# A change to a kernel

A Trainium2 kernel in raw Bass. Each change is traced through the code before it is run; then its result is given, and at the end why.

## The inputs

From the reference program:

~~~python
kernel_name = 'mk_xattn_ffn_d2_seqx_r4_8c0225'
~~~

The reference program's inputs, by name, type and shape:

~~~text
x: float32 [8, 256, 512]
ctx_512: float32 [8, 256, 128]
L0_xattn_Wq: float32 [512, 512]
L0_xattn_Wkv_expand: float32 [1024, 128]
L0_xattn_Wout: float32 [512, 512]
L0_ffn_W1: float32 [2048, 512]
L0_ffn_W2: float32 [512, 2048]
L1_xattn_Wq: float32 [2048, 512]
L1_xattn_w_kc_q: float32 [16, 128, 384]
L1_xattn_w_kc_kv: float32 [16, 128, 128]
L1_xattn_W_qr: float32 [16, 384, 64]
L1_xattn_W_kr: float32 [16, 128, 64]
L1_xattn_Wo: float32 [512, 2048]
L1_ffn_router_w: float32 [8, 512]
L1_ffn_down_w: float32 [8, 16, 512]
L1_ffn_up_w: float32 [8, 512, 16]
~~~

## The kernel

This version passes the check below. Parts that the changes do not touch are left out, as marked.

~~~python
from contextlib import ExitStack
import concourse.bass as bass
from concourse import mybir
F32 = mybir.dt.float32
# ... lines 5 to 10 stand in the diff
P = 128
B, S, D = 8, 256, 512
TPB = S // P
TILES = B * TPB
DC = D // P
CTX = 128
DMA = 16
EPS = 1e-5
H0, HD0 = 16, 32
GROUPS = H0 // 4
F = 2048
FC = F // P
MAGIC = 1.5 * 2.0 ** 23
H1, R1 = 16, 64
PAIRS = H1 // 2
E, EI = 8, 16
G = E * EI
def products(pe, out, pairs, start=True, stop=True):
    last = None
    for n, (lh, ll, rh, rl) in enumerate(pairs):
        pe.matmul(out, ll, rh, start=start and n == 0, stop=False)
        pe.matmul(out, lh, rl, start=False, stop=False)
        last = pe.matmul(out, lh, rh, start=False, stop=stop and n == len(pairs) - 1)
    return last
def f32(ap):
    return ap.bitcast(F32)
class Memory:
    def __init__(self, nc, phase):
        self.nc, self.phase, self.stack = nc, phase, ExitStack()
    def __enter__(self):
        self.stack.__enter__()
        return self
    def __exit__(self, *a):
        return self.stack.__exit__(*a)
    def sb(self, name, shape, dt=F32):
        return self.stack.enter_context(self.nc.sbuf_tensor(f"{self.phase}_{name}", shape, dt))
    def ps(self, name, shape, dt=F32):
        return self.stack.enter_context(self.nc.psum_tensor(f"{self.phase}_{name}", shape, dt))
    def sem(self, name):
        return self.stack.enter_context(self.nc.semaphore(f"{self.phase}_{name}"))
    def block(self):
        return self.nc.Block()
class Store:
    UNIT = 4 * 1024
    def __init__(self, nc, memory, units):
        self.nc, self.offset = nc, -(-nc.sbuf_base // 32) * 32
        memory.sb("store", [P, units * self.UNIT // 4])
    def place(self, name, start, shape, dt=F32):
        return self.nc.alloc_sbuf_tensor_at(name, shape, dt, offset=self.offset + start * self.UNIT)[:]
def tile_stats(dve, x_tile, stats, mean_var):
    dve.bn_stats(stats, x_tile)
    dve.drain()
    return dve.bn_aggr(mean_var, stats)
def inverse_deviations(nc, phase, mv, rstd, loads=(), scale=1.0):
    with Memory(nc, phase) as m:
# ... lines 66 to 69 left out
        with m.block() as block:
            @block.sync
            def _(sp):
                for dst, src, arrived in loads:
                    sp.dma_start(dst, src).then_inc(arrived, DMA)
# ... lines 75 to 88 left out
            def _(act):
                act.wait_ge(var_ready, 1)
                act.activation(dev[:, :], var[:, :], ACT.Sqrt).then_inc(dev_ready, 1)
CH = 4
ACT_POS, DVE_POS = 4, 8
SUM_ACT, SUM_DVE, SIGN_AT = (4, 17), (10, 36), (9, 23)
def quantise_at(i, j):
    return 20 + j if i == 0 else 47 + j if j < 2 else 48 + j
def pool_deviations(pool, mv, rstd, var, sq, power, tiles, scale=1.0):
    pool.tensor_scalar(var[:, :], mv[:, tiles, 1], EPS, None, ALU.add)
    pool.drain()
    pool.tensor_tensor(rstd[:, tiles], var[:, :], power[:, :], ALU.pow)
    pool.drain()
    pool.tensor_tensor(sq[:, :], rstd[:, tiles], rstd[:, tiles], ALU.mult)
    pool.drain()
    pool.tensor_tensor(sq[:, :], sq[:, :], var[:, :], ALU.mult)
    pool.drain()
    pool.tensor_scalar(sq[:, :], sq[:, :], -0.5 * scale, 1.5 * scale, ALU.mult, ALU.add)
    pool.drain()
    pool.tensor_tensor(rstd[:, tiles], rstd[:, tiles], sq[:, :], ALU.mult)
    return pool.drain()
STEPS0 = [["S0", "lnt0+", "pv2'", "T3'", "proj0"],
          ["S1", "pv3'", "proj1", "out0'", "T0"],
          ["S2", "v0", "out1'", "pv0", "proj2", "T1"],
          ["S3", "lnt1+", "v1", "pv1", "proj3", "T2"]]
BEGIN0 = ["lnt0", "lnt1", "proj0", "proj1"]
FIRST0 = [["S0", "proj2'", "proj3'", "lnt0~", "lnt1~", "v0'", "v1'"],
          ["S1", "proj0", "proj1", "T0"],
          ["S2", "v0", "pv0", "proj2", "T1"],
          ["S3", "lnt0+", "lnt1+", "v1", "pv1", "proj3", "T2"]]
END0 = ["pv2'", "T3'", "pv3'", "xt0", "out0'", "out1'"]
MEANS0 = {(2, 1): ["S1", "pv3'", "proj1", "out0'", "mean0", "T0"], (5, 2): ["S2", "v0", "out1'", "pv0", "mean1", "proj2", "T1"]}
BANKS0 = 4
def steps_of_layer0():
    for x in BEGIN0:
        yield x.rstrip("0123"), 0, int(x[-1])
    for b in range(B + 1):
        slots = [END0] if b == B else FIRST0 if b == 0 else STEPS0
        for n, slot in enumerate(slots):
            for x in MEANS0.get((b, n), slot):
                kind, i = x.rstrip("'~+0123"), int(x.strip("'~+")[-1])
                own = b + (1 if kind in ("proj", "v") or "~" in x else 0) + (2 if "+" in x else 0) - (1 if "'" in x else 0)
                if kind == "xt":
                    own = 0
                if not 0 <= own < B:
                    continue
                if kind == "mean":
                    own = 0
                for part in (("TY", "TZ", "TX") if kind == "T" else (kind,)):
                    yield part, own, i
def layer0_attention(nc, io, X, mv, rstd, ident, identb, store, w1, w2, w_mean, early):
    SCALE = float(HD0) ** -0.5
    with Memory(nc, "a") as m:
# ... lines 142 to 156 stand in the diff
        w_raw = [store.place(f"w{i + 1}_raw", 0, [P, CH * F]) for i in range(2)]
        w_src = (io["w1"].rearrange("(c p) n -> p c n", p=P), io["w2"].rearrange("(k c p) n -> k p c n", p=P, k=CH))
        w_in = [[m.sem(f"w{i + 1}_in{k}") for k in range(CH)] for i in range(2)]
        ones, part, total, limit = (m.sb("ones", [P, P]), m.sb("part", [P, 2, 12]), m.sb("total", [P, 2]), m.sb("limit", [P, 2]))
        thrown = store.place("w_thrown", 25, [P, 2 * D], BF16)
        ones_ready, act_summed, w_summed, crossed, limit_ready, signed, quantised, restated = (
            m.sem(n) for n in ("ones_ready", "act_summed", "w_summed", "crossed", "limit_ready", "signed", "quantised", "restated"))
        def quantised_part(i, start, width):
            k, at = start // F, start % F
            flat = w1[:, k, :] if i == 0 else w2[k].rearrange("p c n -> p (c n)")
            return flat[:, at:at + width]
        y = store.place("y0", 26, [P, TPB, D])
        early_xq, early_xqT, early_s1 = early
        early_yr = store.place("early_yr", 27, [P, D])
        early_amax, early_unit, early_scale = (m.sb(n, [P, TPB]) for n in ("early_amax", "early_unit", "early_scale"))
        early_y_ready, early_quant, early_turned = m.sem("early_y_ready"), m.sem("early_quant"), m.sem("early_turned")
        yT_h = m.sb("yT_h0", [P, DC, S], F32R)[:], store.place("a_yT_h1", 19, [P, DC, S], F32R)
        yT_l = m.sb("yT_l0", [P, DC, S], F32R)[:], store.place("a_yT_l1", 20, [P, DC, S], F32R)
        ctx_raw = [m.sb(f"ctx_raw{i}", [P, S]) for i in range(2)]
        cT_h = [m.sb(f"cT_h{i}", [P, S], F32R) for i in range(2)]
        cT_l = [m.sb(f"cT_l{i}", [P, S], F32R) for i in range(2)]
        qk_h, qk_l = m.sb("qk_h", [P, 2, GROUPS, S], F32R), m.sb("qk_l", [P, 2, GROUPS, S], F32R)
        V = [store.place(f"V0_{i}", at, [P, TPB, D]) for i, at in enumerate((27, 18))]
        neg_max, sums, inv = (m.sb(n, [P, 2, 2, 2]) for n in ("neg_max", "sums", "inv"))
        probs = [m.sb(f"probs{i}", [P, 4, 3 * P]) for i in range(2)]
        pT = m.sb("pT", [P, 4, 3 * P])
        c_h, c_l = m.sb("c_h", [P, 4, S], F32R), m.sb("c_l", [P, 4, S], F32R)
        stats = m.sb("stats", [P, TPB, 6])
        s = m.ps("s", [P, 4, D])
        work = [m.ps(f"work{i}", [P, D]) for i in range(BANKS0)]
        ctx_in, ctx_hi, ctx_lo = m.sem("ctx_in"), m.sem("ctx_hi"), m.sem("ctx_lo")
        y_ready, y_turned, y_hi, y_lo = (m.sem(n) for n in ("y_ready", "y_turned", "y_hi", "y_lo"))
        projected, proj_hi, proj_lo = m.sem("projected"), m.sem("proj_hi"), m.sem("proj_lo")
        valued, v_moved = m.sem("valued"), m.sem("v_moved")
        scored, maxed, exped, inverted, normed = (m.sem(n) for n in ("scored", "maxed", "exped", "inverted", "normed"))
        p_turned, k0_copied, k1_copied = m.sem("p_turned"), m.sem("k0_copied"), m.sem("k1_copied")
        weighted, c_hi, c_lo = m.sem("weighted"), m.sem("c_hi"), m.sem("c_lo")
        put_out, added = m.sem("put_out"), m.sem("added")
        steps = [step for step in steps_of_layer0()]
        pieces = [step for step in steps if step[0] != "S"]
        bank_of = {piece: n % BANKS0 for n, piece in enumerate(pieces)}
        held_by = {piece: pieces[n - BANKS0] for n, piece in enumerate(pieces) if n >= BANKS0}
        with m.block() as block:
            @block.sync
            def _(sp):
                x_tiles = io["x"].rearrange("(t p) d -> p t d", p=P)
                wq, wo = (io[name].rearrange("(c p) n -> p c n", p=P) for name in ("wq0", "wo0"))
                def load_x(i):
                    tiles = slice(*loads[i])
                    sp.dma_start(X[:, tiles, :], x_tiles[:, tiles, :]).then_inc(x_in[i], DMA)
                def load_context(b):
                    if b >= 2:
                        sp.wait_ge(ctx_lo, b - 1)
                    sp.dma_start(ctx_raw[b % 2][:, :], io["ctxT"][:, b * S:(b + 1) * S]).then_inc(ctx_in, DMA)
                def load_w2(k):
                    sp.wait_ge(quantised, 4 * (k + 1))
                    sp.dma_start(w_raw[1][:, k * F:(k + 1) * F].rearrange("p (c n) -> p c n", c=FC // CH), w_src[1][k]
                                 ).then_inc(w_in[1][k], DMA)
                load_x(0)
                load_x(1)
                sp.dma_start(ident[:, :], io["ident"]).then_inc(ident_in, DMA)
                for c in range(DC):
                    sp.dma_start(wq_raw[:, c, :], wq[:, c, :]).then_inc(wq_in[c], DMA)
                load_context(0)
# ... lines 221 to 227 stand in the diff
                for i in range(3, len(loads)):
                    load_x(i)
                sp.dma_start(wo_raw, wo).then_inc(wo_in, DMA)
                sp.wait_ge(ctx_in, 2 * DMA)
                load_context(2)
                sp.wait_ge(ctx_in, 3 * DMA)
                load_context(3)
# ... lines 235 to 241 stand in the diff
                for b in range(4, B):
                    sp.wait_ge(ctx_in, b * DMA)
                    load_context(b)
                    if b >= B - 2:
                        load_w2(b - (B - 2))
                load_w2(2)
                load_w2(3)
            @block.tensor
            def _(pe):
                def take_bank(piece):
                    if piece in held_by:
                        kind, b, i = held_by[piece]
                        slot = b * 4 + i
                        if kind == "lnt":
                            pe.wait_ge(y_lo, b * TPB + i + 1)
                        elif kind == "proj":
                            pe.wait_ge(proj_lo, slot + 1)
                        elif kind == "v":
                            pe.wait_ge(v_moved, b * TPB + i + 1)
                        elif kind == "pv":
                            pe.wait_ge(c_lo, slot + 1)
                        elif kind == "out":
                            pe.wait_ge(added, b * TPB + i + 1)
                        elif kind == "mean":
                            pe.wait_ge(limit_ready, i + 1)
                        elif kind == "TX":
                            pe.wait_ge(k1_copied, slot + 1)
                        else:
                            pe.wait_ge(k0_copied, 2 * slot + (1 if kind == "TY" else 2))
                    return work[bank_of[piece]]
                def scores(b, i):
# ... lines 273 to 279 stand in the diff
                        out, tok, keys = slice(t * P, t * P + width), slice(t * P, (t + 1) * P), slice(0, width)
                        for n, (q, k) in enumerate(((qk_l, qk_h), (qk_h, qk_l), (qk_h, qk_h))):
                            for h in range(4):
# ... lines 283 to 291 stand in the diff
                        pe.wait_ge(ident_in, DMA)
                        pe.wait_ge(y0_ready, 1)
                    else:
                        pe.wait_ge(y_ready, (b - 1) * TPB + i + 1)
                    for c in range(DC):
                        last = pe.transpose(out[:, c * P:(c + 1) * P], y[:, i, c * P:(c + 1) * P], ident[:, :])
                    last.then_inc(y_turned, 1)
                def project(b, i, out):
                    h, l, ch, cl = yT_h[b % 2], yT_l[b % 2], cT_h[b % 2], cT_l[b % 2]
                    if i == 0:
                        pe.wait_ge(y_lo, (b + 1) * TPB)
                        if b == 0:
                            pe.wait_ge(wq_lo, DC)
                    cols = slice(i * P, (i + 1) * P)
                    products(pe, out[:, 0:S], [(wq_h[:, c, cols], wq_l[:, c, cols], h[:, c, :], l[:, c, :])
                                               for c in range(DC)])
                    if i == 0:
                        pe.wait_ge(ctx_lo, b + 1)
                        if b == 0:
                            pe.wait_ge(k_lo, 1)
                    products(pe, out[:, S:2 * S], [(wkv_h[:, cols], wkv_l[:, cols], ch[:, :], cl[:, :])]).then_inc(projected, 1)
                def values(b, i, out):
                    pe.wait_ge(ctx_lo, b + 1)
                    if b == 0 and i == 0:
                        pe.wait_ge(v_lo, 1)
                    tok = slice(i * P, (i + 1) * P)
                    products(pe, out[:, :], [(cT_h[b % 2][:, tok], cT_l[b % 2][:, tok], wkv_h[:, D:2 * D], wkv_l[:, D:2 * D])]
                             ).then_inc(valued, 1)
                def turn_probs(kind, b, i, out):
                    slot = b * 4 + i
                    pe.wait_ge(normed, 2 * slot + (1 if kind == "TY" else 2))
                    if kind == "TX":
                        for h in range(4):
                            last = pe.transpose(out[:, h * P:(h + 1) * P], probs[i % 2][:, h, 2 * P:3 * P], ident[:, :])
                    else:
                        for j in range(2):
                            h = j + (2 if kind == "TZ" else 0)
                            for t in range(2):
                                last = pe.transpose(out[:, (2 * j + t) * P:(2 * j + t + 1) * P],
                                                    probs[i % 2][:, h, t * P:(t + 1) * P], ident[:, :])
                    last.then_inc(p_turned, 1)
                def weigh_values(b, i, out):
                    slot = b * 4 + i
                    if i == 0:
                        pe.wait_ge(v_moved, (b + 1) * TPB)
                    pe.wait_ge(k0_copied, 2 * slot + 2)
                    for h in range(4):
                        head, rows = slice((4 * i + h) * HD0, (4 * i + h + 1) * HD0), slice(32 * h, 32 * h + 32)
                        pe.matmul(out[rows, 0:S], V[b % 2][:, 0, head], pT[:, h, 0:S], start=True, stop=False,
                                  tile_position=(0, 32 * h))
                    pe.wait_ge(k1_copied, slot + 1)
                    for h in range(4):
                        head, rows = slice((4 * i + h) * HD0, (4 * i + h + 1) * HD0), slice(32 * h, 32 * h + 32)
                        last = pe.matmul(out[rows, P:S], V[b % 2][:, 1, head], pT[:, h, S:S + P], start=False, stop=True,
                                         tile_position=(0, 32 * h))
                    last.then_inc(weighted, 1)
                def project_out(b, i, out):
# ... lines 349 to 352 left out
                    tok = slice(i * P, (i + 1) * P)
                    products(pe, out[:, :], [(c_h[:, j, tok], c_l[:, j, tok], wo_h[:, j, :], wo_l[:, j, :])
# ... lines 355 to 359 left out
                def turn_early_tokens(out):
                    pe.wait_ge(early_quant, 1)
                    for c in range(DC):
                        last = pe.transpose(out[:, 0:D // 2].bitcast(BF16)[:, c * P:(c + 1) * P], early_xq[0][:, c * P:(c + 1) * P],
                                            identb[:, :])
# ... lines 365 to 387 left out
            def _(act):
# ... lines 389 to 412 left out
                def exponentials(b, i, pair, q):
# ... lines 414 to 418 left out
                    at = slice(q * P, (2 * q + 1) * P)
# ... lines 420 to 464 left out
                for i in range(2):
                    half = slice(i * D, (i + 1) * D)
                    act.wait_ge(wkv_in[i], DMA)
                    act.activation(wkv_h[:, half], wkv_raw[:, half], ACT.Copy).then_inc(wkv_hi, 1)
# ... lines 469 to 512 left out
                    weights_at(b, 2)
                    split_proj(b + 1, 2)
                    copy_probs(b, 1)
                    weights_at(b, 3)
                    if b == 0:
                        split_y(2, 0)
                    split_y(b + 2, 1)
                    exponentials(b, 3, 0, 0)
                    split_c(b, 1)
                    exponentials(b, 3, 0, 1)
                    exponentials(b, 3, 1, 0)
                    exponentials(b, 3, 1, 1)
                    split_proj(b + 1, 3)
                copy_probs(B - 1, 2)
                split_c(B - 1, 2)
                copy_probs(B - 1, 3)
                split_c(B - 1, 3)
                act.wait_ge(early_turned, 1)
                act.activation(early_xqT.rearrange("p c t -> p (c t)"),
                               work[bank_of["xt", 0, 0]][:, 0:D // 2].bitcast(BF16), ACT.Copy)
            @block.gpsimd
            def _(pool):
                def normalise_y(b, i):
                    if not b < B:
                        return
                    pool.wait_ge(y_turned, (b - 1) * TPB + i + 1)
                    tile = b * TPB + i
                    pool.tensor_scalar(y[:, i, :], X[:, tile, :], mv[:, tile, 0:1], rstd[:, tile:tile + 1],
                                       ALU.subtract, ALU.mult).then_inc(y_ready, 1)
                def normalise(b, i):
                    for pair in range(2):
                        pool.wait_ge(inverted, 2 * (b * 4 + i) + pair + 1)
                        for q in range(2):
                            p = probs[i % 2][:, 2 * pair:2 * pair + 2, q * P:(2 * q + 1) * P]
                            last = pool.tensor_tensor(p, p, inv[:, pair, q, :].unsqueeze(2).broadcast_to([P, 2, (q + 1) * P]),
                                                      ALU.mult)
                        last.then_inc(normed, 1)
                def split_wo(c):
                    pool.wait_ge(wo_hi, c + 1)
                    pool.tensor_tensor(wo_l[:, c, :], wo_raw[:, c, :], f32(wo_h[:, c, :]), ALU.subtract).then_inc(wo_lo, 1)
                def deviations(b):
                    pool.wait_ge(measured, b + 1)
                    return pool_deviations(pool, mv, rstd, var, sq, power, slice(b * TPB, b * TPB + TPB), SCALE)
                def early_tokens():
                    pool.wait_ge(y_turned, TILES)
                    for i in range(TPB):
                        pool.tensor_scalar(y[:, i, :], X[:, i, :], mv[:, i, 0:1], rstd[:, i:i + 1], ALU.subtract, ALU.mult
                                           ).then_inc(early_y_ready, 1)
                def feed_forward_deviations(b):
                    pool.wait_ge(restated, b + 1)
                    pool_deviations(pool, mv, rstd, var, sq, power, slice(b * TPB, b * TPB + TPB))
                pool.memset(power[:, :], -0.5)
                pool.memset(ones[:, :], 1.0).then_inc(ones_ready, 1)
                deviations(0).then_inc(rstd0_ready, 1)
# ... lines 567 to 575 stand in the diff
                normalise_y(1, 0)
                normalise_y(1, 1)
                for b in range(B):
                    normalise(b, 0)
                    if b == 0:
                        deviations(2)
                        normalise_y(2, 0)
                        normalise_y(2, 1)
                    normalise(b, 1)
                    if b == 0:
                        for c in range(DC):
                            split_wo(c)
                    if b + 3 < B:
                        deviations(b + 3)
                    if b > 0:
                        normalise_y(b + 3, 0)
                    normalise(b, 2)
                    if b > 0:
                        normalise_y(b + 3, 1)
                    if b == B - 1:
                        early_tokens()
                    normalise(b, 3)
                    if b == 0:
                        normalise_y(3, 0)
                        normalise_y(3, 1)
                    else:
                        feed_forward_deviations(b - 1)
            @block.vector
            def _(dve):
                def split_context(b):
                    if not b < B:
                        return
                    dve.wait_ge(ctx_hi, b + 1)
                    dve.tensor_tensor(cT_l[b % 2][:, :], ctx_raw[b % 2][:, :], f32(cT_h[b % 2][:, :]), ALU.subtract).then_inc(ctx_lo, 1)
                def split_y(b, i):
                    if not b < B:
                        return
                    dve.wait_ge(y_hi, b * TPB + i + 1)
                    tok, out = slice(i * P, (i + 1) * P), work[bank_of["lnt", b, i]]
                    dve.tensor_tensor(yT_l[b % 2][:, :, tok], out[:, :].rearrange("p (c t) -> p c t", c=DC),
                                      f32(yT_h[b % 2][:, :, tok]), ALU.subtract).then_inc(y_lo, 1)
                def split_proj(b, i):
                    if not 0 <= b < B:
                        return
                    dve.wait_ge(proj_hi, b * 4 + i + 1)
                    out = work[bank_of["proj", b, i]]
                    dve.tensor_tensor(qk_l[:, :, i, :], out[:, :].rearrange("p (a t) -> p a t", a=2), f32(qk_h[:, :, i, :]),
                                      ALU.subtract).then_inc(proj_lo, 1)
                def maxima(b, i, pair):
                    if pair == 0:
                        dve.wait_ge(scored, b * 4 + i + 1)
                    for q in range(2):
                        last = dve.tensor_reduce(neg_max[:, pair, q, :], s[:, 2 * pair:2 * pair + 2, q * P:(2 * q + 1) * P],
# ... lines 629 to 724 left out
                dve.tensor_tensor(wkv_l[:, 0:D], wkv_raw[:, 0:D], f32(wkv_h[:, 0:D]), ALU.subtract).then_inc(k_lo, 1)
# ... lines 726 to 810 left out
                def quantise_early_tokens(i):
                    one = slice(i, i + 1)
# ... lines 813 to 832 left out
def layer0_feed_forward(nc, io, X, mv, rstd, identb, w1, w2, mean, early, ahead, ahead_in):
    with Memory(nc, "b") as m:
# ... lines 835 to 863 left out
        with m.block() as block:
            @block.sync
            def _(sp):
                wq, kcq, wqr, kckv = ahead
                sp.dma_start(kcq, io["kcq"].rearrange("h (c p) k -> p h c k", p=P)).then_inc(ahead_in, DMA)
                sp.dma_start(wqr, io["wqr"].rearrange("h (c p) r -> p h c r", p=P)).then_inc(ahead_in, DMA)
                sp.dma_start(wq, io["wq1"].rearrange("(h k) d -> k h d", k=P)).then_inc(ahead_in, DMA)
                sp.dma_start(kckv, io["kckv"].rearrange("h k d -> k h d")).then_inc(ahead_in, DMA)
            @block.tensor
            def _(pe):
                def step(t, par):
                    if has(t, 0):
                        pe.wait_ge(h_quant, t + 1)
                        after(pe, h_copied, 2 * t)
                        for c in range(FC):
                            last = pe.transpose(hT[:, c, :], hq[:, c * P:(c + 1) * P], identb[:, :])
# ... lines 880 to 901 left out
                    if has(t, 3):
# ... lines 903 to 905 left out
                        for c in range(DC):
                            last = pe.transpose(xT[:, c, :], rounded[:, c * P:(c + 1) * P], identb[:, :])
# ... lines 908 to 910 left out
            def _(act):
                def step(t, par):
# ... lines 913 to 922 left out
                    if has(t, 2):
                        for n in range(2):
                            act.wait_ge(upped, 2 * t + n + 5)
                            cols = slice(n * F // 2, (n + 1) * F // 2)
# ... lines 927 to 933 left out
            def _(pool):
                pool.memset(power[:, :], -0.5)
                for t in range(EARLY, TILES):
                    if t == TILES // 2:
                        pool.wait_ge(remeasured, 1)
                        pool_deviations(pool, mv, rstd, var, sq, power, slice(TILES - TPB, TILES))
# ... lines 940 to 1001 left out
def score_weights(nc, A_h, A_l, ahead, ahead_in, ident, loads, kr, kr_h, kr_l, kr_in, tokens_and_context):
    with Memory(nc, "cw") as w:
# ... lines 1004 to 1013 left out
        with w.block() as block:
            @block.sync
            def _(sp):
                for dst, src, arrived in loads[0]:
                    sp.dma_start(dst, src).then_inc(arrived, DMA)
                sp.wait_ge(midT_made, 2)
                for dst, src, arrived in loads[1]:
                    sp.dma_start(dst, src).then_inc(arrived, DMA)
# ... lines 1022 to 1025 left out
            def _(pe):
                pe.wait_ge(ahead_in, 4 * DMA)
                for p in range(PAIRS):
                    out = banks[p // PB][:, p % PB * P:(p % PB + 1) * P]
                    for c in range(3):
                        for i in range(2):
                            last = pe.matmul(out[i * R1:(i + 1) * R1, :], wqr[:, 2 * p + i, c, :], kcq[:, 2 * p + i, c, :],
                                             start=c == 0, stop=c == 2, tile_position=(0, i * R1))
                    if p % PB == PB - 1:
                        last.then_inc(midT_made, 1)
                for g in range(2):
                    pe.wait_ge(midT_moved, g + 1)
                    for p in range(g * PB, (g + 1) * PB):
                        last = pe.transpose(turned[g][:, p % PB * P:(p % PB + 1) * P], midT[:, p, :], ident[:, :])
                    last.then_inc(mid_made, 1)
                def turn_weight(n):
# ... lines 1042 to 1045 left out
                    for p in range(g * PB, (g + 1) * PB):
                        last = pe.transpose(turned[n % 4][:, p % PB * P:(p % PB + 1) * P], AT[:, p, c * P:(c + 1) * P],
                                            ident[:, :])
                    last.then_inc(A_made, 1)
                for p in range(PAIRS):
# ... lines 1051 to 1053 left out
                    for i in range(2):
                        last = pe.matmul(banks[2 + p % 2][i * R1:(i + 1) * R1, :], mid[:, 2 * p + i, :], wq[:, 2 * p + i, :],
                                         start=True, stop=True, tile_position=(0, i * R1))
# ... lines 1057 to 1085 left out
            def _(dve):
                for n in range(2 * DC):
                    cols = slice(n // DC * D, (n // DC + 1) * D)
# ... lines 1089 to 1093 left out
def layer1_attention(nc, io, X, mv, rstd, ident, store, ahead, ahead_in, expert_raw, expert_in, first):
    with Memory(nc, "c") as m:
        A_h, A_l = (store.place(name, at, [P, DC, H1 * R1], F32R) for name, at in (("A_h", 21), ("A_l", 0)))
        VO_h, VO_l = (store.place(name, at, [P, H1, D], F32R) for name, at in (("VO_h", 4), ("VO_l", 12)))
        wo, wo_in = store.place("wo1", 12, [P, H1, D]), m.sem("wo_in")
# ... lines 1099 to 1118 left out
        def tokens_and_context(pool):
            pool.memset(all_power[:, :], -0.5)
            pool.drain()
            pool_deviations(pool, mv, rstd, all_var, all_sq, all_power, slice(0, TILES))
# ... lines 1123 to 1127 left out
        first_context = io["ctx1"][0:1, :, :, :].rearrange("b p a s -> p (b a) s")
        score_weights(nc, A_h, A_l, ahead, ahead_in, ident,
                      (((table[:], io["table"], table_in), (ctx_raw[:], first_context, ctx_in), (kr[:], io["kr"], kr_in)),
                       ((wo, io["wo1"].rearrange("(h k) n -> k h n", k=P), wo_in),)),
# ... lines 1132 to 1134 left out
        own = (slice(0, R1), slice(R1, P))
        neg_max, sums, inv = m.sb("neg_max", [P, 4]), m.sb("sums", [P, 4]), m.sb("inv", [P, 4])
        probs = [store.place(f"probs1_{i}", at, [P, 4, S]) for i, at in enumerate((20, 25))]
        pT_h, pT_l = m.sb("pT_h", [P, 2, 2 * S], F32R), m.sb("pT_l", [P, 2, 2 * S], F32R)
        c_h, c_l = (store.place(name, at, [P, 2 * S], F32R) for name, at in (("c1_h", 26), ("c1_l", 27)))
# ... lines 1140 to 1162 left out
        def b_no(b, slot, what, last=False):
# ... lines 1164 to 1171 left out
        with m.block() as block:
            @block.sync
            def _(sp):
                for dst, name in zip(expert_raw, ("wd", "wu", "iota")):
                    src = io[name].rearrange("(c p) n -> p c n", p=P) if name == "wd" else io[name]
                    sp.dma_start(dst[:], src).then_inc(expert_in, DMA)
                for b in range(1, B):
                    sp.wait_ge(kv_ready, b)
                    sp.dma_start(ctx_raw[:], io["ctx1"][b:b + 1, :, :, :].rearrange("b p a s -> p (b a) s")
                                 ).then_inc(ctx_in, DMA)
            @block.gpsimd
            def _(pool):
# ... lines 1184 to 1187 left out
                def deviations(b):
                    pool.wait_ge(measured, b + 1)
                    pool_deviations(pool, mv, rstd, var, sq, all_power[:, 0:TPB], slice(b * TPB, b * TPB + TPB))
# ... lines 1191 to 1204 left out
                for i, cols in enumerate((slice(0, G + E), slice(G + E, S))):
# ... lines 1206 to 1211 left out
            def _(pe):
                def transpose_y(b, t):
                    bank, made = ((bank_a, a_made), (bank_b, b_made))[t]
                    pe.wait_ge(y_ready, b * TPB + t + 1)
                    for c in range(DC):
                        last = pe.transpose(bank[:, c * P:(c + 1) * P], y[:, t, c * P:(c + 1) * P], ident[:, :])
                    last.then_inc(made, 1)
                def project(par, p, n):
                    pe.wait_ge(a_free, n)
                    cols = slice(p * P, (p + 1) * P)
# ... lines 1222 to 1225 left out
                def scores(b, p, n_proj):
# ... lines 1227 to 1229 left out
                    k = slice(S, 2 * S)
                    for t in range(TPB):
                        q = slice(t * P, (t + 1) * P)
# ... lines 1233 to 1237 left out
                def transpose_probs(s, p):
                    pe.wait_ge(normed, s + 1)
                    for k in range(2):
# ... lines 1241 to 1244 left out
                        for hq in range(4):
                            last = pe.transpose(turn[k][:, hq * P:(hq + 1) * P], probs[p % 2][:, hq, k * P:(k + 1) * P], ident[:, :])
                        last.then_inc(turned, 1)
                def attend(s, par, n):
                    pe.wait_ge(b_free, n)
                    for k in range(2):
                        pe.wait_ge(turn_lo, 2 * s + k + 1)
                        kv = slice(k * P, (k + 1) * P)
# ... lines 1253 to 1314 left out
                for t in range(TPB):
                    for c in range(DC):
                        last = pe.transpose(score[t][:].rearrange("p a s -> p (a s)")[:, c * P:(c + 1) * P],
                                            first_y[0][:, t, c * P:(c + 1) * P], ident[:, :])
# ... lines 1319 to 1391 left out
            def _(dve):
# ... lines 1393 to 1397 left out
                def split_y(t, n):
                    bank, hi, free = ((bank_a, a_hi, a_free), (bank_b, b_hi, b_free))[t]
                    dve.wait_ge(hi, n + 1)
                    cols = slice(t * P, (t + 1) * P)
# ... lines 1402 to 1480 left out
def layer1_experts(nc, out_dram, X, mv, rstd, ident, iota, first):
    GE, WIDTH = G + E, 256
    UP = 3
    with Memory(nc, "d") as m:
# ... lines 1485 to 1491 left out
        chosen, mask = m.sb("chosen", [P, TPB, 2, E]), two("mask", [P, TPB, E])
# ... lines 1493 to 1510 left out
        with m.block() as block:
            @block.sync
            def _(sp):
                dst = out_dram.rearrange("(t p) d -> p t d", p=P)
                for tile in range(TILES):
                    sp.wait_ge(added, tile + 1)
                    sp.dma_start(dst[:, tile, :], X[:, tile, :]).then_inc(stored, DMA)
                sp.wait_ge(stored, TILES * DMA)
            @block.tensor
            def _(pe):
# ... lines 1521 to 1528 left out
                def expert_out(b):
                    pe.wait_ge(g_lo, b + 1)
                    for t in range(TPB):
                        tile, tok = b * TPB + t, slice(t * P, (t + 1) * P)
                        if tile >= UP:
                            pe.wait_ge(added, tile - UP + 1)
                        products(pe, up[tile % UP][:, :], [(g_h[b % 2][:, tok], g_l[b % 2][:, tok], wu_h[:, :], wu_l[:, :])]
                                 ).then_inc(upped, 1)
                def turn_gated(b):
# ... lines 1538 to 1540 left out
                    for t in range(TPB):
                        last = pe.transpose(turn_g[:, t * P:(t + 1) * P], act_h[b % 2][:, t, :], ident[:, :])
                    last.then_inc(g_turned, 1)
                def turn_y(b):
# ... lines 1545 to 1547 left out
                    for t in range(TPB):
                        for c in range(DC):
                            last = pe.transpose(turn[:, t, c, :], y[b % 2][:, t, c * P:(c + 1) * P], ident[:, :])
# ... lines 1551 to 1593 left out
            def _(pool):
# ... lines 1595 to 1598 left out
                def apply_gates(b):
# ... lines 1600 to 1602 left out
                    gates = gate[b % 2][:].rearrange("p t e -> p (t e)").unsqueeze(2).broadcast_to([P, TPB * E, EI])
                    pool.tensor_tensor(units, units, gates, ALU.mult).then_inc(g_ready, 1)
                pool.memset(power[:, :], -0.5)
                for s in steps:
# ... lines 1607 to 1610 left out
                    if s == 0:
                        pool.wait_ge(measured, 1)
                        pool_deviations(pool, mv, rstd, var, sq, power, slice(TILES - TPB, TILES))
            @block.vector
            def _(dve):
                def choose(b):
# ... lines 1617 to 1630 left out
                    dve.tensor_tensor(chosen[:], iota[:, :].unsqueeze(1).unsqueeze(1).broadcast_to([P, TPB, 2, E]),
                                      index_f[:].unsqueeze(3).broadcast_to([P, TPB, 2, E]), ALU.is_equal)
                    dve.drain()
                    dve.tensor_tensor(mask[b % 2][:], chosen[:, :, 0, :], chosen[:, :, 1, :], ALU.add)
                def gates(b):
# ... lines 1636 to 1639 left out
                    dve.tensor_tensor(gate[b % 2][:], mask[b % 2][:], w[:], ALU.mult)
                    dve.drain()
                    dve.tensor_tensor(gate[b % 2][:], gate[b % 2][:], total[:, :].unsqueeze(2).broadcast_to([P, TPB, E]),
# ... lines 1643 to 1659 left out
                        for tile in range((s - 1) * TPB, s * TPB):
                            dve.wait_ge(upped, tile + 1)
                            dve.tensor_tensor(X[:, tile, :], X[:, tile, :], up[tile % UP][:, :], ALU.add).then_inc(added, 1)
                    if 0 <= s < B:
                        dve.wait_ge(g_hi, s + 1)
                        dve.tensor_tensor(g_l[s % 2][:, :], turn_g[:, 0:TPB * P], f32(g_h[s % 2][:, :]), ALU.subtract
                                          ).then_inc(g_lo, 1)
def program(nc, io, out):
    with Memory(nc, "g") as g:
        X = g.sb("x", [P, TILES, D])
        mv = g.sb("mean_var", [P, TILES, 2])
        rstd = g.sb("rstd", [P, TILES])
        ident = g.sb("ident", [P, P])
        identb = g.sb("identb", [P, P], BF16)
        store = Store(nc, g, 28)
        w1 = store.place("w1", 21, [P, DC, F], BF16)
        w2 = [store.place(f"w2_{k}", at, [P, FC // CH, D], BF16) for k, at in enumerate((25, 0, 1, 2))]
        w_mean = g.sb("w_mean", [P, 2])
        ahead = (store.place("wq1", 4, [P, H1, D]), store.place("kcq", 12, [P, H1, 3, P]),
                 store.place("wqr", 18, [P, H1, 3, R1]), store.place("kckv", 26, [P, H1, CTX]))
        ahead_in = g.sem("ahead_in")
        early = ([store.place(f"early_xq{i}", 3, [P, 3, D], BF16)[:, i, :] for i in range(TPB)],
                 store.place("early_xqT", 3, [P, 3, DC, P], BF16)[:, 2, :, :], g.sb("early_s1", [P, TPB]))
        expert_raw = (g.sb("wd", [P, DC, G + E]), g.sb("wu", [P, D]), g.sb("iota", [P, E]))
        expert_in = g.sem("expert_in")
        layer0_attention(nc, io, X, mv, rstd, ident, identb, store, w1, w2, w_mean, early)
        layer0_feed_forward(nc, io, X, mv, rstd, identb, w1, w2, w_mean, early, ahead, ahead_in)
        first = ([store.place(f"d_y{i}", 21 + i, [P, TPB, D]) for i in range(2)],
                 store.place("d_yT_h0", 1, [P, TPB, DC, P], F32R), store.place("d_yT_l0", 2, [P, TPB, DC, P], F32R),
                 store.place("d_wd_h", 23, [P, DC, S], F32R), store.place("d_wd_l", 24, [P, DC, S], F32R),
                 store.place("d_wu_h", 0, [P, D], F32R), store.place("d_wu_l", 3, [P, D], F32R))
        layer1_attention(nc, io, X, mv, rstd, ident, store, ahead, ahead_in, expert_raw, expert_in, first)
        layer1_experts(nc, out, X, mv, rstd, ident, expert_raw[2], first)
def arrays(x, ctx_512, L0_xattn_Wq, L0_xattn_Wkv_expand, L0_xattn_Wout, L0_ffn_W1, L0_ffn_W2, L1_xattn_Wq, L1_xattn_w_kc_q,
           L1_xattn_w_kc_kv, L1_xattn_W_qr, L1_xattn_W_kr, L1_xattn_Wo, L1_ffn_router_w, L1_ffn_down_w, L1_ffn_up_w):
    import numpy as np
    c = np.ascontiguousarray
    x, ctx = np.asarray(x), np.asarray(ctx_512)
    def tokens(a):
        return a.reshape(TPB, P, CTX).transpose(1, 0, 2).reshape(P, S)
    swapped = np.concatenate([ctx[..., CTX // 2:], ctx[..., :CTX // 2]], -1)
    ctx1 = np.stack([np.stack([tokens(ctx[b]), ctx[b].T, tokens(swapped[b]), swapped[b].T], 1) for b in range(B)])
    inv_freq = np.float32(1.0) / np.float32(10000.0) ** (np.arange(0, CTX, 2, dtype=np.float32) / np.float32(CTX))
    freqs = np.arange(S, dtype=np.float32)[:, None] * inv_freq[None, :]
    sin, cos = np.repeat(np.sin(freqs), 2, axis=-1), np.repeat(np.cos(freqs), 2, axis=-1)
    sin = sin * np.where(np.arange(CTX) < CTX // 2, -1, 1).astype(np.float32)
    table = np.stack([tokens(cos), cos.T, tokens(sin), sin.T], 1).astype(np.float32)
    causal = np.arange(P)[None, :] <= np.arange(P)[:, None]
    return {
        "x": c(x.reshape(B * S, D)),
        "ctxT": c(ctx.reshape(B * S, CTX).T),
        "wq0": c(np.asarray(L0_xattn_Wq).T),
# ... lines 1712 to 1718 stand in the diff
        "wqr": c(L1_xattn_W_qr),
        "wq1": c(L1_xattn_Wq),
        "kckv": c(L1_xattn_w_kc_kv),
        "wo1": c(np.asarray(L1_xattn_Wo).T),
        "kr": c(np.asarray(L1_xattn_W_kr).transpose(1, 0, 2).reshape(CTX, H1 * R1)),
        "table": c(table),
        "ctx1": c(ctx1),
        "wd": c(np.concatenate([np.asarray(L1_ffn_down_w).reshape(E * EI, D).T, np.asarray(L1_ffn_router_w).T], 1)),
        "wu": c(np.asarray(L1_ffn_up_w).transpose(0, 2, 1).reshape(E * EI, D)),
        "iota": np.tile(np.arange(E, dtype=np.float32), (P, 1)),
    }
def kernel(**inputs):
    import concourse.bacc as bacc
    import numpy as np
    from concourse.bass_utils import run_bass_kernel_spmd
    nc = bacc.Bacc("TRN2", target_bir_lowering=False, num_devices=1)
    placed = arrays(**inputs)
    io = {n: nc.dram_tensor(f"in_{n}", a.shape, mybir.dt.from_np(a.dtype), kind="ExternalInput").ap()
          for n, a in placed.items()}
    out = nc.dram_tensor("out", (B * S, D), F32, kind="ExternalOutput").ap()
    program(nc, io, out)
    r = run_bass_kernel_spmd(nc, [{f"in_{n}": a for n, a in placed.items()}], core_ids=[0])
    return np.asarray(r.results[0]["out"]).reshape(B, S, D)
~~~

## The check

Each version is built for the chip and then run in the instruction-level simulator with its race detector on. The run must end, and the outputs must be finite and agree with the reference within bounds. A version can fail by a data race, a semaphore race, a deadlock, NaN or inf, wrong values, a read of memory that it has not written, or a refusal by the build. The simulator fills memory that was never written with NaN and refuses most reads of bytes that still belong to an earlier tile. The race detector takes semaphore waits and drains, with what follows from them, as order. Queue order serves between TensorE's matmuls and transposes, except in the row-tile case below; on another engine it does not order a compute instruction's write after an earlier compute instruction's read, whatever the distance. It also counts as data races, when nothing orders them, two engines on one PSUM bank and 32-partition quadrant, reads included; two matmuls from different row tiles of one tiling mode into one bank and quadrant; and two Pool instructions in which different Q7 cores both read or both write the same 16 partitions, the cores being counted from each operand's start partition. A wait on an engine's compute instruction covers its earlier compute instructions. Most reads of SBUF or PSUM bytes last written under another tensor's name are refused, padding included.

## Change 1, to the kernel above

~~~diff
--- before.py
+++ after.py
@@ -5,6 +5,7 @@
 F32R = mybir.dt.float32r
 BF16 = mybir.dt.bfloat16
 U32 = mybir.dt.uint32
+U16 = mybir.dt.uint16
 ALU = mybir.AluOpType
 ACT = mybir.ActivationFunctionType
 AX = mybir.AxisListType
@@ -142,15 +143,15 @@
         wq_h, wq_l, wo_h, wo_l = (store.place(name, at, [P, DC, D], F32R)
                                   for name, at in (("wq0_h", 8), ("wq0_l", 10), ("wo0_h", 14), ("wo0_l", 16)))
         wkv_h, wkv_l = store.place("wkv0_h", 12, [P, 2 * D], F32R), store.place("wkv0_l", 13, [P, 2 * D], F32R)
-        maskb = m.sb("maskb", [P, P], BF16)
+        mask = m.sb("mask", [P, 4, P], BF16)
         wq_raw, wo_raw = (store.place(name, at, [P, DC, D]) for name, at in (("wq0_raw", 0), ("wo0_raw", 3)))
-        wkv_raw, maskf = store.place("wkv0_raw", 2, [P, 2 * D]), store.place("mask_raw", 5, [P, P])
+        wkv_raw = store.place("wkv0_raw", 2, [P, 2 * D])
         var, sq, power = m.sb("var", [P, TPB]), m.sb("sq", [P, TPB]), m.sb("power", [P, TPB])
         first_stats = m.sb("first_stats", [P, TILES, 6])
         loads = [(0, 1), (1, 2)] + [(TPB * b, TPB * b + TPB) for b in range(1, B)]
         x_in, wq_in = [m.sem(f"x_in{i}") for i in range(len(loads))], [m.sem(f"wq_in{c}") for c in range(DC)]
         wkv_in, wo_in = [m.sem(f"wkv_in{i}") for i in range(2)], m.sem("wo_in")
-        ident_in, mask_in, masked = m.sem("ident_in"), m.sem("mask_in"), m.sem("masked")
+        ident_in, mask_in = m.sem("ident_in"), m.sem("mask_in")
         wq_hi, wq_lo, wkv_hi, k_lo, v_lo, wo_hi, wo_lo = (
             m.sem(n) for n in ("wq_hi", "wq_lo", "wkv_hi", "k_lo", "v_lo", "wo_hi", "wo_lo"))
         measured, rstd0_ready, y0_ready = m.sem("measured"), m.sem("rstd0_ready"), m.sem("y0_ready")
@@ -221,7 +222,7 @@
                 for i in range(2):
                     half = slice(i * D, (i + 1) * D)
                     sp.dma_start(wkv_raw[:, half], io["wkv0"][:, half]).then_inc(wkv_in[i], DMA)
-                sp.dma_start(maskf, io["mask"]).then_inc(mask_in, DMA)
+                sp.dma_start(mask[:].bitcast(U16), io["mask"].rearrange("p (q k) -> p q k", q=4)).then_inc(mask_in, DMA)
                 load_x(2)
                 sp.wait_ge(ctx_in, DMA)
                 load_context(1)
@@ -235,7 +236,7 @@
                 sp.wait_ge(wq_lo, DC)
                 sp.wait_ge(k_lo, 1)
                 sp.wait_ge(v_lo, 1)
-                sp.wait_ge(masked, 1)
+                sp.wait_ge(mask_in, DMA)
                 sp.wait_ge(wo_lo, DC)
                 for k in range(CH):
                     sp.dma_start(w_raw[0][:, k * F:(k + 1) * F], w_src[0][:, k, :]).then_inc(w_in[0][k], DMA)
@@ -273,7 +274,7 @@
                     slot = b * 4 + i
                     pe.wait_ge(proj_lo, slot + 1)
                     if slot == 0:
-                        pe.wait_ge(masked, 1)
+                        pe.wait_ge(mask_in, DMA)
                     if slot > 0:
                         pe.wait_ge(exped, 2 * slot)
                     for t, width in enumerate((P, S)):
@@ -283,9 +284,12 @@
                                 rows = slice(32 * h, 32 * h + 32)
                                 pe.matmul(s[:, h, out], q[rows, 0, i, tok], k[rows, 1, i, keys], start=t == 0 and n == 0,
                                           stop=False, tile_position=(32 * h, 0))
-                    for h in range(4):
-                        pe.matmul(s[:, h, 0:P], identb[:, :], maskb[:, :], start=False, stop=False)
-                        last = pe.matmul(s[:, h, 2 * P:3 * P], identb[:, :], maskb[:, :], start=False, stop=True)
+                    for q in range(4):
+                        for h in range(4):
+                            rows, tok = slice(32 * h, 32 * h + 32), slice(32 * q, 32 * q + 32)
+                            last = pe.matmul(s[tok, h, 0:4 * P].rearrange("p (t k) -> p t k", t=2)[:, :, 0:P], identb[rows, rows],
+                                             mask[rows, q, :].unsqueeze(1).broadcast_to([32, 2, P]), start=False, stop=True,
+                                             tile_position=(32 * h, 32 * q))
                     last.then_inc(scored, 1)
                 def turn_y(b, i, out):
                     if b == 0:
@@ -567,9 +571,6 @@
                 pool.wait_ge(y0_ready, 1)
                 pool.wait_ge(ident_in, DMA)
                 pool.tensor_copy(identb[:, :], ident[:, :])
-                pool.wait_ge(mask_in, DMA)
-                pool.tensor_copy(maskb[:, :], maskf)
-                pool.drain().then_inc(masked, 1)
                 pool.wait_ge(wkv_hi, 2)
                 pool.tensor_tensor(wkv_l[:, D:2 * D], wkv_raw[:, D:2 * D], f32(wkv_h[:, D:2 * D]), ALU.subtract).then_inc(v_lo, 1)
                 deviations(1)
@@ -1712,7 +1713,7 @@
         "wkv0": c(np.asarray(L0_xattn_Wkv_expand).T),
         "wo0": c(np.asarray(L0_xattn_Wout).T),
         "ident": np.eye(P, dtype=np.float32),
-        "mask": np.where(causal, 0.0, -2.0 ** 127).astype(np.float32),
+        "mask": np.tile(np.where(causal, 0, 0xFF00).astype(np.uint16).reshape(4, 32, P).transpose(1, 0, 2).reshape(32, 4 * P), (4, 1)),
         "w1": c(np.asarray(L0_ffn_W1).T),
         "w2": c(np.asarray(L0_ffn_W2).T),
         "kcq": c(np.asarray(L1_xattn_w_kc_q).transpose(0, 2, 1)),
~~~

### Trace

1. The hunks, in order.
 - New dtype name `U16`.
 - `maskb` [128,128] bf16 becomes `mask` [128,4,128] bf16. `maskf`, at store unit 5, and semaphore `masked` go.
 - SP loads `mask` directly through a uint16 view, +16 on `mask_in`.
 - SP's gate before the `w_raw[0]` loads becomes `mask_in`.
 - PE's gate for slot 0 of `scores` becomes `mask_in`.
 - The mask matmuls become 16 tiles of 32×32, at `(32 * h, 32 * q)`, into `s`.
 - Pool loses `wait_ge(mask_in)`, the mask copy and `pool.drain().then_inc(masked, 1)`.
 - The host mask becomes uint16, rearranged.

2. Host values. 0xFF00 as bf16 has sign 1, exponent 0xFE and mantissa 0, which is -2^127, the old constant. The reshape (4,32,P), transpose (1,0,2), reshape and tile put `causal[32q+m, k]` at partition 32h+m, column q·128+k, for every h. The SP view `p (q k) -> p q k` gives [128,4,128] on both sides, uint16 to uint16, so no cast is asked of a hardware-generated DMA. The bytes are written under the name `mask`, the name PE reads.

3. Do the tiled matmuls give the same sum? Take q=1, h=2: `identb[64:96, 64:96]` is a 32×32 identity, and the moving operand is `mask[64:96, 1, :]` repeated twice, [32,2,128]. The output is `s[32:64, 2, ...]` viewed as (t=2, 256) cut to 0:128, so columns 0–127 and 256–383. The old code wrote exactly 0:P and 2P:3P. Row m receives causal row 32+m, which is right for partition 32+m. The values agree for q=0 and q=3 likewise.

4. Are position and accumulation legal? Both operands start at partition 32h and the output at 32q, which matches `(32h, 32q)`. Bank h of `s` is 512 fp32, one whole bank. The first score matmul has `start=t == 0 and n == 0` with M=128, which clears the bits of all four quadrants of bank h. The columns 0–383 are then written by t=0 (0–127) and t=1 (128–383), so every mask column has its bit set and the mask adds. The output is 256 columns, under 512.

5. Can different row tiles meet in one bank and quadrant? Row tile h writes only bank h: the score matmuls use `(32 * h, 0)` into `s[:, h, out]`, and the masks use `(32h, 32q)` into `s[tok, h, ...]`. For h=0 and h=1 the banks are 0 and 1. The Trainium skill says the hazard between TensorE writes is different row tiles on one bank; that never happens here. The increment on the last matmul (q=3, h=3) covers the earlier ones, as its engine-tiling page has matmuls completing in program order.

6. Space, since the SBUF total is near 208 KiB (212,992 bytes). Global: x 32768, mean_var 128, rstd 64, ident 512, identb 256, store 114688, w_mean and early_s1 64 padded, wd 2176, wu 2048, iota 32: 152,736. Phase a:
 - mask 1024, var/sq/power 96, first_stats 384, ones 512, part 96, total and limit 64, early scalars 96: 2272.
 - yT pair 8192, ctx_raw and cT 6144, qk 16384, row statistics 96, probs 12288, pT 6144, c pair 8192, stats 64: 57,504.
 The total is 212,512, leaving 480 bytes if nothing else is reserved below. The growth of 768 fits on the printed lines; a builder reserve is not shown.

7. The removed wait in SP. `masked` once kept `w_raw[0]` (units 0–7) from overwriting `maskf` at unit 5. `maskf` is gone, so nothing there needs it. `mask` lies outside the store and is never reloaded.

8. What else did `masked` carry? Old Pool ran `pool.tensor_copy(identb[:, :], ident[:, :])`, then the mask copy, then `pool.drain().then_inc(masked, 1)`. PE's `wait_ge(masked, 1)` therefore covered the write of `identb` too. Now PE waits `pe.wait_ge(mask_in, DMA)`, which an SP DMA raises; that says nothing of Pool. Does another wait cover the write of `identb` before PE's first read, in `scores(0, 0)`?

9. Pool increments after that copy, in order: `v_lo` (1), then nothing from `deviations(1)`, whose drain carries no increment here, then `y_ready` from `normalise_y(1, 0)` and `(1, 1)`, then `normed`. The earlier ones, `ones_ready` and `rstd0_ready`, precede the copy and do not cover it.
 PE's order is BEGIN0 (lnt0, lnt1, proj0, proj1), then FIRST0, which opens with "S0". The waits before S0:
 - `turn_y(0, ...)` waits `ident_in` and `y0_ready`; Pool itself waits `y0_ready` before the copy, so that event is a predecessor.
 - `project(0, 0)` waits `y_lo` 2, `wq_lo` 4, `ctx_lo` 1, `k_lo` 1. The printed writers of `y_lo`, `ctx_lo` and `k_lo` are DVE. `wq_lo` is not raised in Pool's code: the fully visible start of the Pool block has no such increment.
 - `scores(0, 0)` waits `proj_lo` 1, raised by DVE after `proj_hi`.
 PE's `v_lo` wait is in `values` at b=0, i=0, and "v0'" comes after S0. Its `y_ready` wait is in `turn_y(1, i)`, "lnt0~", also after S0.

10. Could the order come indirectly through DVE or ACT? It would need one of them to wait on `v_lo`, `y_ready` or later Pool work before `split_proj(0, 0)`. `normed` depends on scores themselves. `v_lo` is waited for in print only by SP, before the w1 loads that also wait `wo_lo`, after `normalise(0, 1)`, and by `values`. Parts of ACT and DVE are left out, but every printed use of these signals comes later. The pair stays unordered: Pool's write of `identb` against PE's read as stationary operand at slot 0.

11. Would stale bytes also be read? Pool starts the copy right after `y0_ready`, while PE must first turn y, project and wait for the splits, so on a usual schedule the values have landed. The values would then be right, and the fault shows as lack of order rather than NaN. Later slots come after `v_lo` was met and are covered. `turn_early_tokens` is covered too.

12. Weighing. The mask layout, accumulation, row tiles and DMA all hold, and space fits narrowly with a small risk of refusal. The unordered write of `identb` against the first mask matmul does not depend on schedule for a detector that counts only waits and drains. The forecast is a data race on `identb` in SBUF at `scores(0, 0)`.

Verdict before the run: it fails with a data race (chance of passing: 8 in 100).

### Result

The version failed with a data race.

~~~text
RaceCondition: Single-core race (core 0)
READ(g_identb) without proper synchronization with prior op WRITE(g_identb) which is Pool instruction #14, but this READ is only synchronized with Pool instructions through #13.
Prior Instruction I-4104 :  PL TensorCopy wait:S[a_ident_in]>=16 out=[dt.bfloat16@g_identb_set:[[128, 128], [1, 128]]] in=[dt.float32@g_ident_set:[[128, 128], [1, 128]]] 
Current Instruction I-212 :  PE Matmult out=[dt.float32@a_s_set:[[2048, 32], [256, 2], [1, 128]]] in=[dt.bfloat16@a_mask_set:[[512, 32], [0, 2], [1, 128]], dt.bfloat16@g_identb_set:[[128, 32], [1, 32]]] start_tensor_calc=False stop_tensor_calc=True tile_size=(32, 32) tile_position=(0, 0) 
~~~

## Trying a fix

Step 8 found it: I-4104, Pool #14, is the `identb` copy, and I-212 is the first mask matmul, q=0, h=0. Deleting `masked` removed its only cover. The copy needs its own increment, awaited by PE at slot 0; waiting on `v_lo` would add unrelated work.

~~~diff
--- before.py
+++ after.py
@@ -152,5 +152,5 @@
         x_in, wq_in = [m.sem(f"x_in{i}") for i in range(len(loads))], [m.sem(f"wq_in{c}") for c in range(DC)]
         wkv_in, wo_in = [m.sem(f"wkv_in{i}") for i in range(2)], m.sem("wo_in")
-        ident_in, mask_in = m.sem("ident_in"), m.sem("mask_in")
+        ident_in, mask_in, identb_ready = m.sem("ident_in"), m.sem("mask_in"), m.sem("identb_ready")
         wq_hi, wq_lo, wkv_hi, k_lo, v_lo, wo_hi, wo_lo = (
             m.sem(n) for n in ("wq_hi", "wq_lo", "wkv_hi", "k_lo", "v_lo", "wo_hi", "wo_lo"))
@@ -276,4 +276,5 @@
                     if slot == 0:
                         pe.wait_ge(mask_in, DMA)
+                        pe.wait_ge(identb_ready, 1)
                     if slot > 0:
                         pe.wait_ge(exped, 2 * slot)
@@ -571,5 +572,5 @@
                 pool.wait_ge(y0_ready, 1)
                 pool.wait_ge(ident_in, DMA)
-                pool.tensor_copy(identb[:, :], ident[:, :])
+                pool.tensor_copy(identb[:, :], ident[:, :]).then_inc(identb_ready, 1)
                 pool.wait_ge(wkv_hi, 2)
                 pool.tensor_tensor(wkv_l[:, D:2 * D], wkv_raw[:, D:2 * D], f32(wkv_h[:, D:2 * D]), ALU.subtract).then_inc(v_lo, 1)
~~~

The increment rides on the copy itself, so PE's wait orders every mask matmul after the whole of `identb`. Pool reaches the copy after `y0_ready` and `ident_in`, neither of which needs scores, so no cycle forms. The semaphore takes the place of `masked`, and SBUF is unchanged. What remains is a fault hidden behind the first, in the 32×32 tiles or the mask view; steps 3 to 5 speak against one. Chance of passing: 90 in 100.

The patched version passed the check.

The pass confirms that an increment on the `identb` copy and a slot 0 wait supply the missing order; the patched version was not run on a chip. The patch cures the fault and orders only this pair directly. It gives up no part of the change, and PE still waits for Pool at slot 0, as it did before the change. Later readers of `identb` follow the same wait, so no other printed place needs mending.

## Why change 1 failed

The deciding rule is that engines are ordered only through semaphores: the Trainium skill's architecture page says so. In the passing kernel `pool.drain().then_inc(masked, 1)` stood after the `identb` copy, so PE's `pe.wait_ge(masked, 1)` covered that write as well as the mask.

On a chip nothing makes PE wait for Pool either, so a late copy would feed unwritten weights to the mask matmul; the long path before slot 0 makes that improbable.

The trace in hindsight. The forecast was right, and by the right cause: steps 8 and 9 hold.

Steps 9 and 10 rest partly on left-out ACT and DVE lines; the message confirms their conclusion. The pass of the patched version settles the doubts of steps 3 to 6 for the check: mask layout, row tiles, accumulation and the space total that step 6 left open. Step 11's view that the values would usually be right was not tested by a run.

To carry over. When a copy and its semaphore are removed, list every earlier read and write on that engine which the same increment covered. For each, find a remaining order, direct or through other engines, before every conflicting access that relied on that increment: a read or a write after a write, or a write after a read, and in one PSUM bank and quadrant another engine's read after a read too.
